# A change to a kernel

A Trainium2 kernel in raw Bass. Each change is traced through the code before it is run; then its result is given, and at the end why.

## The inputs

The reference program's inputs, by name, type and shape:

~~~text
x: float32 [3125, 256]
src: int32 [50000]
dst: int32 [50000]
edge_weight: float32 [50000]
L0_gnn_weight1: float32 [64, 256]
L0_gnn_weight2: float32 [64, 256]
L0_gnn_gamma: float32 [256]
L0_gnn_beta: float32 [256]
L0_ffn_W_gat: float32 [256, 16]
L0_ffn_att_src: float32 [4, 4]
L0_ffn_att_dst: float32 [4, 4]
L0_ffn_b_gat: float32 [16]
L0_ffn_ln_gamma: float32 [16]
L0_ffn_ln_beta: float32 [16]
L0_ffn_W1: float32 [4, 256, 512]
L0_ffn_b1: float32 [4, 512]
L0_ffn_W2: float32 [4, 512, 256]
L0_ffn_b2: float32 [4, 256]
L0_ffn_edge_index: int32 [2, 32768]
L1_gnn_W_qkv: float32 [256, 768]
L1_gnn_b_qkv: float32 [768]
L1_gnn_W_out: float32 [256, 256]
L1_gnn_b_out: float32 [256]
L1_ffn_gate_w: float32 [256, 16]
L1_ffn_gate_b: float32 [16]
L1_ffn_w1: float32 [16, 256, 512]
L1_ffn_b1: float32 [16, 512]
L1_ffn_w2: float32 [16, 512, 256]
L1_ffn_b2: float32 [16, 256]
L1_ffn_gamma: float32 [256]
L1_ffn_beta: float32 [256]
~~~

## The kernel

This version passes the check below. Parts that the changes do not touch are left out, as marked.

~~~python
from contextlib import ExitStack
import concourse.bass as bass
from concourse import mybir
F32 = mybir.dt.float32
BF16 = mybir.dt.bfloat16
I32 = mybir.dt.int32
F16 = mybir.dt.float16
ALU = mybir.AluOpType
ACT = mybir.ActivationFunctionType
AX = mybir.AxisListType.X
P = 128
N = 3125
# ... lines 13 to 31 left out
NI = 4 * IB
GI = 16
NGI = NI // GI
IU = 112
NU = 4 * IU
NGU = NU // GI
# ... lines 38 to 40 left out
KZ = 4
VR = 16
JS, CT, CB = 12, 2, 6
NBK = NGI - 2 * CT
# ... lines 45 to 49 left out
QT = 4
# ... lines 51 to 53 left out
class Count:
    def __init__(self, eng, sem):
        self.eng, self.sem, self.base, self.n, self.start = eng, sem, 0, 0, 0
    def inc(self, ins):
        ins.then_inc(self.sem, 1)
        self.n += 1
    def wait(self):
        if not (isinstance(self.base, int) and self.base + self.n == 0):
# ... lines 62 to 65 left out
    def at(self, i, per):
        if isinstance(i, int) and i == 0:
# ... lines 68 to 72 left out
def loop(eng, trips, body, first=0):
    body(first)
    if trips > first + 1:
        with eng.Fori(first + 1, trips) as i:
            body(i)
def zero(i):
    return isinstance(i, int) and i == 0
def row(tile, t):
    return tile[:, bass.ds(t, 1), :].rearrange("p a d -> p (a d)")
def table_rows(tab):
    return tab.rearrange("(t p) f -> p t f", p=P)
def kernel_body(nc, x, src, dst, edge_weight, g0_w1, g0_w2, g0_gamma, g0_beta, f0_wgat,
# ... lines 85 to 105 left out
        def sem(name):
            own_sems.append(nc.alloc_semaphore(name=name + tag))
            return own_sems[-1]
# ... lines 109 to 112 left out
    def hold(eng, sem, value):
        if isinstance(value, int):
            eng.wait_ge(sem, value)
        else:
            name = str(eng.engine)
            if name not in ticks:
                ticks[name] = top.enter_context(nc.semaphore("tick_" + name.split(".")[-1]))
            eng.wait_ge(sem, value)
            eng.sem_inc(ticks[name], 1)
    with top:
# ... lines 123 to 125 left out
        ones = keep_sb(top, "ones", [P, P])
# ... lines 127 to 142 left out
        def start_phase():
            ctx, sb, ps, sem = phase()
            with ctx:
# ... lines 146 to 148 left out
                with nc.Block() as block:
# ... lines 150 to 154 left out
                    def _(dve):
                        c = Count(dve, made)
                        c.inc(v.memset(X[:, NT - 1, :], 0.0))
                        c.inc(v.memset(ones[:, :], 1.0))
# ... lines 159 to 162 left out
                        for tile, op in ((ident, ALU.is_equal), (upper, ALU.is_ge), (below, ALU.is_lt)):
                            c.seq(v.tensor_scalar(tile[:, :], iota_free[:, :], iota_part[:, :], None, op))
        def items_phase(srcI, dlI, wI, tile_row, key_rows, nbrU, dlN, tile_u, goal_rows, zeros, XN, xn_table):
            ctx, sb, ps, sem = phase()
            with ctx:
# ... lines 168 to 201 left out
                with nc.Block() as block:
# ... lines 203 to 211 left out
                    def _(act):
                        def root(g):
                            act.wait_ge(stats, (g + 1) * GT)
                            a.activation(sd[:, group(g)], mv[:, group(g), 1], ACT.Sqrt, bias=eps_col[:, :]).then_inc(rooted, 1)
# ... lines 216 to 249 left out
                    def _(dve):
# ... lines 251 to 274 left out
                        c.inc(v.tensor_scalar(odds[:, :], ones[:, :], oddf[:, 0:1], None, ALU.mult))
# ... lines 276 to 302 left out
                        for k in range(4):
                            c.inc(v.tensor_scalar(pick[:, k, :], chunk_f[:, :], pc[:, k:k + 1], None, ALU.is_equal))
# ... lines 305 to 312 left out
                        c.inc(v.tensor_copy(srcI[:, :], psI[1][:, 0:NI]))
# ... lines 314 to 328 left out
                        for k in range(4):
                            c.inc(v.tensor_scalar(pick2[:, k, :], chunk_2[:, :], pc[:, k:k + 1], None, ALU.is_equal))
# ... lines 331 to 354 left out
                    def _(pe):
                        pe.wait_ge(below_t, 1)
                        nc.tensor.matmul(psS[:, NT:2 * NT - 1], odds[:, :], under_t[:, :], start=True, stop=True)
                        nc.tensor.matmul(psS[:, 0:NT - 1], ones[:, :], under_t[:, :], start=True, stop=True).then_inc(summed, 1)
                        pe.wait_ge(spread_s, 1)
                        for k in range(4):
                            ins = nc.tensor.matmul(psT[:, k * IB:(k + 1) * IB], ones[0:IB, :], spread[0:IB, k, :], start=True, stop=True)
# ... lines 362 to 372 left out
                        for k in range(4):
                            ins = nc.tensor.matmul(psU[:, k * IU:(k + 1) * IU], ones[0:IU, :], spread2[0:IU, k, :], start=True, stop=True)
# ... lines 375 to 384 left out
        def run_flags(dve, c, dstf, nextf, NJ, keep, pen, cont, tmp):
            c.seq(v.memset(keep[:, 0:1], 0.0))
            c.seq(v.tensor_tensor(keep[:, 1:NJ], dstf[:, 1:NJ], dstf[:, 0:NJ - 1], ALU.is_equal))
            c.seq(v.tensor_scalar(pen[:, :], keep[:, :], 1.0, BIG, ALU.subtract, ALU.mult))
            c.seq(v.tensor_tensor(tmp[:, 0:1], dstf[:, NJ - 1:NJ], nextf[:, :], ALU.is_equal))
# ... lines 390 to 473 left out
        def gnn0_phase(srcI, dlI, wI, tile_row, key_rows, XN, tile_u, goal_rows, H, gam, bet,
                       keyC, lo, hi, carried, first, endrow, none_row, firstrow, pay_out):
            ctx, sb, ps, sem = phase()
            with ctx:
# ... lines 478 to 481 left out
                kb, same = sb("kb", [P, 2, GI, P]), sb("same", [P, 2, GI, P])
                hot = sb("hot", [P, 2, GI, P])
                of_units = lambda t: t.rearrange("p s i e -> p (s i e)")[:, 0:NGU * PW].rearrange("p (g w) -> p g w", w=PW)
                wide, pens = of_units(kb[:, :, :, :]), of_units(same[:, :, :, :])
# ... lines 486 to 500 left out
                psB, psV, psR = ps("psB", [P, 2, QT, P]), ps("psV", [P, 2, 2, D]), ps("psR", [P, 512])
# ... lines 502 to 507 left out
                iotas, onesies, histed, splits, equals, looked, selected, spots, gathered, sorted_, cleared = (
                    sem(n) for n in ("iotas", "onesies", "histed", "splits", "equals", "looked", "selected", "spots", "gathered", "sorted", "cleared"))
                Bs, Vs = sb("Bs", [P, 2, QT, P]), sb("Vs", [P, VR, D])
# ... lines 511 to 516 stand in the diff
                added = [sem(f"added{k}") for k in range(NTAB)]
                ready, chain, built, ranked, weighed, b_done, b_out, expanded, rows_out, placed = (
                    sem(n) for n in ("ready", "chain", "built", "ranked", "weighed", "b_done", "b_out", "expanded", "rows_out", "placed"))
                minus = {(1, 0), (2, 0), (3, 0), (2, 1), (3, 2), (1, 3)}
# ... lines 521 to 526 stand in the diff
                        def keys(m, s, z):
                            at = bass.ds(m * GI + z * (GI // KZ), GI // KZ)
                            sp.dma_start(kb[:, s, z * (GI // KZ):(z + 1) * (GI // KZ), :].rearrange("p i e -> p (i e)"),
                                         key_rows[at, :].rearrange("i e -> (i e)").partition_broadcast(P)).then_inc(kb_in[s], 16)
                        for m in range(2):
                            for z in range(KZ):
                                keys(m, m, z)
                        def sort_keys(k, s):
                            sp.dma_start(keyB[:, s, :, :].rearrange("p j e -> p (j e)"),
                                         sort_tabs[0][bass.ds(k * JS * P, JS * P)].partition_broadcast(P)).then_inc(keyB_in[s], 16)
                        def sort_lows(k, s):
                            sp.dma_start(lowB[:, s, :, :].rearrange("p j e -> p (j e)"),
                                         sort_tabs[1][bass.ds(k * JS * P, JS * P)].partition_broadcast(P)).then_inc(lowB_in[s], 16)
# ... lines 540 to 546 left out
                                    sp.dma_start(Ht[64 * (ra % 2):64 * (ra % 2) + 64, ra // 2, 64 * cb:64 * cb + 64],
                                                 wd[:, 64 * comp:64 * comp + 64]).then_inc(h_in, 16)
                        sp.dma_start(gam[:, :], g0_gamma.rearrange("(m p) -> p m", p=P), allow_slow_non_contiguous=True).then_inc(h_in, 16)
                        sp.dma_start(bet[:, :], g0_beta.rearrange("(m p) -> p m", p=P), allow_slow_non_contiguous=True).then_inc(h_in, 16)
# ... lines 551 to 559 stand in the diff
                                    hold(sp, equals, k - 1)
                                    sort_keys(k, s)
                                    hold(sp, onesies, k)
                                    sort_lows(k + 1, 1 - s)
                        for b in range(1, CT + 1):
                            ahead(b)
                        sp.wait_ge(onesies, 1)
# ... lines 567 to 573 stand in the diff
                        sp.dma_start(pen_tab.rearrange("g p w -> p g w"), pens[:, :, :]).then_inc(pens_out, 16)
                        sp.wait_ge(gates_s, 1)
                        sp.dma_start(gate_tab, gates[:, :, :, :].rearrange("g n h i -> g (n h i)")).then_inc(pens_out, 16)
                        sp.wait_ge(pens_out, 32)
                    @block.vector
                    def _(dve):
                        c = Count(dve, chain)
                        c.inc(v.tensor_scalar(spare[:, :], iota_part[:, :], float(NP), None, ALU.add))
                        c.inc(v.memset(nil[:, :], 0.0))
                        c.seq(v.memset(halves[:, :], 0.5))
# ... lines 584 to 589 stand in the diff
                        c.inc(v.memset(zeroh[:, :], 0.0))
                        c.inc(v.memset(resets[:, :, 1:JS + 1], 1.0))
                        c.inc(v.memset(resets[:, :, 0:1], 0.0))
                        dve.wait_ge(iotas, 1)
                        c.seq(v.tensor_copy(iota_h[:, :], iota_i[:, :]))
                        dve.sem_inc(cleared, 1)
                        def build(k, s, nth):
                            cols = bass.ds(k * JS, JS)
                            hold(dve, lowB_in[s], 16 * nth)
                            v.tensor_scalar(lowT[:, s, :, :].rearrange("p j e -> p (j e)"), lowB[:, s, :, :].rearrange("p j e -> p (j e)"),
                                            iota_part[:, 0:1], None, ALU.is_equal)
                            v.tensor_tensor(onelo[:, s, :, :], iota_free[:, :].unsqueeze(1).broadcast_to([P, JS, P]),
                                            lo[:, cols].unsqueeze(2).broadcast_to([P, JS, P]), ALU.is_equal)
                            v.tensor_tensor(onehi[:, s, :, :], iota_free[:, 0:NH].unsqueeze(1).broadcast_to([P, JS, NH]),
                                            hi[:, cols].unsqueeze(2).broadcast_to([P, JS, NH]), ALU.is_equal).then_inc(onesies, 1)
                        def choose(k, s):
# ... lines 606 to 617 left out
                            if not isinstance(k, int) or k >= 2:
                                hold(dve, gathered, k - 1)
                            for u in range(JS):
                                v.tensor_scalar(hot_row[:, s, u, :], iota_h[:, 0:P], part[:, 0, u:u + 1], None, ALU.is_equal)
                                ins = v.tensor_scalar(hot_col[:, s, u, :], iota_h[:, :], part[:, 1, u:u + 1], carried[:, bass.ds(k * JS + u, 1)],
                                                      ALU.is_equal, ALU.mult)
                            ins.then_inc(spots, 1)
                        def count_on(i, s):
                            m = 2 * i + s
                            c.inc(v.tensor_copy(keyS[:, :], keyC[:, bass.ds(m * JS, JS)]))
# ... lines 628 to 636 left out
                            for u in range(JS):
                                ins = v.scalar_tensor_tensor(junk2[:, u, :], keyB[:, s, u, :], keyS[:, u:u + 1], below[:, :],
                                                             ALU.is_equal, ALU.mult, accum_out=posB[:, u:u + 1])
# ... lines 640 to 650 stand in the diff
                                if u % QT == QT - 1:
                                    ins.then_inc(weighed, 1)
                            hold(dve, ranked, m + 1)
                            c.seq(v.tensor_scalar(lead[:, :], psR[:, 0:GI], rise[:, 0:1], 2.5, ALU.mult, ALU.is_lt))
                            c.seq(v.tensor_tensor(spotf[:, :], off[:, cols], lead[:, :], ALU.mult))
# ... lines 656 to 659 left out
                        def tally(n, s):
                            cols = bass.ds(n * JS, JS)
                            if not isinstance(n, int) or n >= 2:
                                hold(dve, tallied, n - 1)
                            v.tensor_tensor(onelo[:, s, :, :], iota_free[:, :].unsqueeze(1).broadcast_to([P, JS, P]),
                                            lo[:, cols].unsqueeze(2).broadcast_to([P, JS, P]), ALU.is_equal)
                            v.tensor_tensor(onehi[:, s, :, :], iota_free[:, 0:NH].unsqueeze(1).broadcast_to([P, JS, NH]),
                                            hi[:, cols].unsqueeze(2).broadcast_to([P, JS, NH]), ALU.is_equal).then_inc(tallies, 1)
                        def run_starts():
# ... lines 669 to 673 left out
                            c.seq(v.tensor_tensor_scan(scan[:, :], ones[:, 0:NH], tot[:, :], 0.0, ALU.mult, ALU.add))
# ... lines 675 to 692 left out
                        loop(dve, CT, counting)
# ... lines 694 to 710 left out
                        loop(dve, TRIPS, placing, CT)
                        c.end(TRIPS - CT)
# ... lines 713 to 718 left out
                        dve.wait_ge(b_done, NGI * (GI // QT))
                        c.inc(v.memset(gates[:, :, :, :], -BIG))
                        c.inc(v.tensor_copy(start[:, :], tile_u[:, 0:NU:GI]))
                        c.seq(v.tensor_tensor(pens[:, :, 0:P + 1], wide[:, :, 1:P + 2], wide[:, :, 0:P + 1], ALU.is_equal))
# ... lines 723 to 740 left out
                    def _(pe):
                        pe.wait_ge(ready, 1)
# ... lines 743 to 755 left out
                        def look_up(k, s):
                            hold(pe, splits, k + 1)
                            if not isinstance(k, int) or k >= 1:
# ... lines 759 to 768 left out
                        def pairs(b, head, between):
                            def expand(q):
                                hold(pe, b_out, QB * b + q + 1)
                                for h in range(2):
                                    r = 2 * q + h
                                    if not zero(b) or r >= 2:
                                        hold(pe, rows_out, 2 * QB * b + r - 1)
                                    for x in range(2):
                                        u = 2 * r + x
                                        t = pe.value_load(tile_row[0:1, bass.ds(U * b + u, 1)], min_val=0, max_val=NT - 1)
                                        ins = nc.tensor.matmul(psV[:, r % 2, x, :], Bs[:, q % 2, 2 * h + x, :], XN[:, bass.ds(t, 1), :].rearrange("p a d -> p (a d)"),
                                                               start=True, stop=True)
                                    ins.then_inc(expanded, 1)
                            for s in range(2):
                                m = 2 * b + s
# ... lines 784 to 791 stand in the diff
                                    q = s * (GI // QT) + z
                                    hold(pe, weighed, QB * b + q + 1)
                                    if not zero(b) or q >= 2:
                                        hold(pe, b_out, QB * b + q - 1)
                                    for x in range(QT):
                                        u = z * QT + x
                                        ins = nc.tensor.matmul(psB[:, q % 2, x, :], hot[:, s, u, :], same[:, s, u, :], start=True, stop=True)
# ... lines 799 to 807 left out
                        loop(pe, CT, lambda b: pairs(b, lambda b, s: None, batches))
# ... lines 809 to 811 left out
                        nc.tensor.matmul(psL[:, P:P + NH], ones[:, :], counts[:, :], start=True, stop=True).then_inc(summed, 1)
# ... lines 813 to 821 left out
                        loop(pe, TRIPS, lambda b: pairs(b, earlier_blocks, this_block), CT)
                        pe.wait_ge(placed, NGI)
                        look_up(NBK - 1, 1)
                        collect(NBK - 2, 0)
                        pe.wait_ge(b_out, QB * TRIPS)
                        pe.wait_ge(ways_s, 1)
                        for n in range(2):
                            ins = nc.tensor.transpose(psB[0:NGU, 0, n, :], ways[:, n, :], ident[:, :])
                        ins.then_inc(ways_t, 1)
                        collect(NBK - 1, 1)
# ... lines 832 to 837 stand in the diff
                                    r = 2 * q + h
                                    hold(act, expanded, 2 * QB * b + r + 1)
                                    for x in range(2):
                                        u = 2 * r + x
                                        if not zero(b) or u >= VR:
                                            hold(act, added[u % NTAB], 16 * (b * (U // NTAB) + u // NTAB - VR // NTAB + 1))
                                    a.copy(Vs[:, 2 * r % VR:2 * r % VR + 2, :], psV[:, r % 2, :, :]).then_inc(rows_out, 1)
                            for q in range(QB):
                                hold(act, b_done, QB * b + q + 1)
                                if not zero(b) or q >= 2:
                                    hold(act, expanded, 2 * (QB * b + q - 1))
# ... lines 849 to 856 stand in the diff
                        pool.wait_ge(blank, 16 * NTAB * ZP)
                        def body(b):
                            for s in range(2):
                                hold(pool, placed, 2 * b + s + 1)
                                for u in range(GI):
                                    j = s * GI + u
                                    k = j % NTAB
                                    hold(pool, rows_out, U // 2 * b + j // 2 + 1)
                                    if not zero(b) or j >= NTAB:
                                        hold(pool, added[k], 16 * (b * (U // NTAB) + j // NTAB))
                                    pool.indirect_dma_start(out=sum_tabs[k], out_offset=bass.IndirectOffsetOnAxis(ap=spot[:, s, u:u + 1], axis=0),
                                                            in_=Vs[:, j % VR, :], in_offset=None, compute_op=ALU.add).then_inc(added[k], 16)
                        loop(pool, TRIPS, body)
                        for k in range(NTAB):
                            pool.wait_ge(added[k], 16 * (NI // NTAB))
        def sorted_keys(block, sb, ps, sem, first, key_out, keep, pen, cont, src, lows_made):
# ... lines 873 to 888 left out
            def on_vector(dve):
# ... lines 890 to 893 left out
                c.inc(v.tensor_scalar(shift[:, :], iota_free[:, :], lowp[:, 0:1], None, ALU.is_equal))
# ... lines 895 to 899 left out
                c.inc(v.tensor_tensor(hot_row[:, :, :], iota_f[:, 0:P].unsqueeze(1).broadcast_to([P, NT, P]),
                                      part[:, 0, :].unsqueeze(2).broadcast_to([P, NT, P]), ALU.is_equal))
                c.inc(v.tensor_tensor(hot_col[:, :, :], iota_f[:, :].unsqueeze(1).broadcast_to([P, NT, T]),
                                      part[:, 1, :].unsqueeze(2).broadcast_to([P, NT, T]), ALU.is_equal))
# ... lines 904 to 917 left out
                c.seq(v.tensor_scalar(tmp[:, :], iota_part[:, :], float(P - 1), -2.0, ALU.is_equal, ALU.mult))
# ... lines 919 to 937 left out
        def gnn0_dense(H, gam, bet, first, key_out, keep, pen, cont, src, XNT, w_dram, PN, sink):
            ctx, sb, ps, sem = phase()
            with ctx:
# ... lines 941 to 960 left out
                with nc.Block() as block:
# ... lines 962 to 1103 left out
                    def _(act):
# ... lines 1105 to 1114 left out
                        def squash(g):
                            if g >= 2:
                                act.wait_ge(mm2, (g - 1) * GT)
                            for m in range(2):
                                ins = a.activation(tt[:, g % 2, m, :], O1T[:, m, g * GT * P:(g + 1) * GT * P], ACT.Tanh, bias=bia[:, m:m + 1], scale=scl[:, m:m + 1])
                            ins.then_inc(tanhs, 1)
                        def root(g):
                            act.wait_ge(stats, (g + 1) * GT)
                            a.activation(sd[:, group(g)], mv[:, group(g), 1], ACT.Sqrt, bias=eps_col[:, :]).then_inc(rooted, 1)
# ... lines 1124 to 1133 left out
                        a.activation(scl[:, :], col_mv[:, :, 1], ACT.Sqrt, bias=eps_col[:, :]).then_inc(col_sd, 1)
# ... lines 1135 to 1156 left out
        def gat_phase(HG, XNT, b1T, cont, endrow, G):
# ... lines 1158 to 1163 left out
            with ctx:
# ... lines 1165 to 1187 left out
                hidden, acted, rows_out, rows_read = (sem(n) for n in ("hidden", "acted", "rows_out", "rows_read"))
# ... lines 1189 to 1204 left out
                with nc.Block() as block:
                    @block.gpsimd
                    def _(pool):
                        pool.wait_ge(scored, 1)
                        pool.wait_ge(zeroed, 16)
                        for t in range(NT):
                            pool.indirect_dma_start(out=adst_tab, out_offset=bass.IndirectOffsetOnAxis(ap=first2[:, t:t + 1], axis=0),
                                                    in_=HG[:, t, H:2 * H], in_offset=None).then_inc(moved, 16)
                        pool.wait_ge(tabled, 16)
                        pool.indirect_dma_start(out=hd[:, :], out_offset=None, in_=h_tab,
                                                in_offset=bass.IndirectOffsetOnAxis(ap=dst2[:, 0:1], axis=0)).then_inc(first_in, 16)
                        for b in range(NG2 // GB):
                            if b >= GS:
                                pool.wait_ge(got[b % GS], 16 * GB * (b // GS))
                            for j in range(b * GB, (b + 1) * GB):
                                pool.indirect_dma_start(out=ST[:, j, :], out_offset=None, in_=h_tab,
                                                        in_offset=bass.IndirectOffsetOnAxis(ap=src2[:, j:j + 1], axis=0)).then_inc(got[b % GS], 16)
# ... lines 1222 to 1225 left out
                        for t in range(NT):
                            pool.indirect_dma_start(out=own[:, t, :], out_offset=None, in_=gat_tab,
                                                    in_offset=bass.IndirectOffsetOnAxis(ap=endrow[:, t:t + 1], axis=0)).then_inc(own_in, 16)
                    @block.vector
                    def _(dve):
# ... lines 1231 to 1238 left out
                        def one_hots(k):
# ... lines 1240 to 1243 left out
                            c.inc(v.tensor_tensor(hotH[:, k % 2, :, :], iota_free[:, 0:NT].unsqueeze(1).broadcast_to([P, LBN, NT]),
                                                  highf[:, NG2 + k * LBN:NG2 + (k + 1) * LBN].unsqueeze(2).broadcast_to([P, LBN, NT]), ALU.is_equal))
                            c.inc(v.tensor_scalar(hotL[:, k % 2, :, :], lowB[:, k % LSL, :, :], iota_part[:, 0:1], None, ALU.is_equal))
# ... lines 1247 to 1260 left out
                        c.seq(v.tensor_tensor(oh[:, :, :], iota_free[:, :].unsqueeze(1).broadcast_to([P, NT, P]),
                                              cm[:, :].unsqueeze(2).broadcast_to([P, NT, P]), ALU.is_equal))
# ... lines 1263 to 1314 left out
                        c.seq(v.tensor_scalar(eqm[:, :], bc(H), cont[:, :], None, ALU.is_equal))
# ... lines 1316 to 1387 left out
                        for n in range(2):
                            c.seq(v.tensor_reduce(m_[:, n, :], SC[:, :, :], AX, ALU.max))
                            c.seq(v.tensor_tensor(t1[:, :, :], SC[:, :, :], over(m_[:, n, :]), ALU.is_equal))
                            c.seq(v.scalar_tensor_tensor(t1[:, :, :], t1[:, :, :], -float(P), numbers, ALU.mult, ALU.add))
                            c.seq(v.tensor_reduce(first_[:, :], t1[:, :, :], AX, ALU.min))
                            c.seq(v.tensor_tensor(mask[n][:, :, :], t1[:, :, :], over(first_[:, :]), ALU.is_equal))
# ... lines 1394 to 1405 left out
                    def _(pe):
# ... lines 1407 to 1433 left out
                        def down(n):
                            e = n // NG
                            pe.wait_ge(acted, (n + 1) * FC0)
                            for t in range(GT):
# ... lines 1438 to 1442 left out
                                ins.then_inc(rows_out, 1)
                                look_up()
                        def spread_tails():
                            pe.wait_ge(weighed, NLU)
                            pe.wait_ge(diags, 1)
                            nc.tensor.matmul(psL[:, 0, 0:4 * P], ones[:, :], diag[:, 0:4, :].rearrange("p h c -> p (h c)"), start=True, stop=True)
                            nc.tensor.matmul(psL[:, 1, 0:P], ones[:, :], diag[:, H, :], start=True, stop=True).then_inc(spread, 1)
# ... lines 1450 to 1469 left out
                    def _(act):
                        def gelu(n):
                            if n >= 2:
                                act.wait_ge(rows_out, (n - 1) * GT)
                            for f in range(FC0):
                                act.wait_ge(hidden, n * FC0 + f + 1)
                                a.activation(hT[:, n % 2, f, :].rearrange("p (a c) -> p a c", a=2), psH[f % 2][:, :, 0:HN], ACT.Gelu,
                                             bias=b1T[:, n // NG * FC0 + f:n // NG * FC0 + f + 1]).then_inc(acted, 1)
# ... lines 1478 to 1481 left out
                        for n in range(STEPS):
# ... lines 1483 to 1489 left out
                            for t in range(GT):
                                act.wait_ge(rows_out, n * GT + t + 1)
# ... lines 1492 to 1501 left out
                        a.activation(var[:, :], var[:, :], ACT.Sqrt, bias=eps_col[:, :], scale=1.0 / F).then_inc(rooted, 1)
# ... lines 1503 to 1547 left out
        def add_experts_phase(G, table, w_dram, bias, kv, Qs, dlN):
            ctx, sb, ps, sem = phase()
            with ctx:
# ... lines 1551 to 1571 left out
                with nc.Block() as block:
                    @block.sync
                    def _(sp):
# ... lines 1575 to 1583 left out
                        sp.dma_start(bb[:, :], bias.partition_broadcast(P)).then_inc(w_in, 16)
# ... lines 1585 to 1602 left out
                    def _(dve):
# ... lines 1604 to 1624 left out
                        def evacuate(t):
# ... lines 1626 to 1629 left out
                            elif g == 1 and t == g * GT:
# ... lines 1631 to 1659 left out
                    def _(pe):
# ... lines 1661 to 1664 left out
                        def turn_rows(g):
                            for t in tiles(g):
# ... lines 1667 to 1669 left out
                                elif t == 0:
# ... lines 1671 to 1707 left out
                    def _(act):
# ... lines 1709 to 1714 left out
                        def root(g):
                            act.wait_ge(stats, (g + 1) * GT)
                            a.activation(sd[:, group(g)], mv[:, group(g), 1], ACT.Sqrt, bias=eps_col[:, :]).then_inc(rooted, 1)
# ... lines 1718 to 1737 left out
        def gate_phase(SC, E, G, chosen=None, weight=None):
            ctx, sb, ps, sem = phase()
            with ctx:
# ... lines 1741 to 1744 left out
                with nc.Block() as block:
                    @block.vector
                    def _(dve):
# ... lines 1748 to 1750 left out
                        for n in range(2):
                            c.seq(v.tensor_reduce(m[:, n, :], SC[:, :, :], AX, ALU.max))
                            c.seq(v.tensor_tensor(t1[:, :, :], SC[:, :, :], over(m[:, n, :]), ALU.is_equal))
                            c.seq(v.scalar_tensor_tensor(t1[:, :, :], t1[:, :, :], -float(P), numbers, ALU.mult, ALU.add))
                            c.seq(v.tensor_reduce(first[:, :], t1[:, :, :], AX, ALU.min))
                            c.seq(v.tensor_tensor(mask[n][:, :, :], t1[:, :, :], over(first[:, :]), ALU.is_equal))
# ... lines 1757 to 1781 left out
        def dispatch_phase(chosen, token_of, place_of, block_expert, b1T, room, W2r):
# ... lines 1783 to 1785 left out
            with ctx:
# ... lines 1787 to 1807 left out
                with nc.Block() as block:
# ... lines 1809 to 1818 left out
                    def _(pe):
                        pe.wait_ge(marked, 1)
                        nc.tensor.matmul(psTot[:, 0:E * NT], ones[:, :], flat(both[:, :, :]), start=True, stop=True)
# ... lines 1822 to 1831 left out
                    def _(dve):
# ... lines 1833 to 1869 left out
                        for g in range(NG):
# ... lines 1871 to 1874 left out
                            c.inc(v.tensor_tensor(hot_row[:, g % 2, :, :], iota_free[:, :].unsqueeze(1).broadcast_to([P, HB, P]), wide(side(0), P), ALU.is_equal))
                            c.seq(v.tensor_tensor(hot_col[:, g % 2, :, :], iota_free[:, 0:KB].unsqueeze(1).broadcast_to([P, HB, KB]), wide(side(1), KB), ALU.is_equal))
# ... lines 1877 to 1889 left out
        def sparse_experts_phase(block_expert, token_of, place_of, W1r, W2r, b1T, room):
# ... lines 1891 to 1893 left out
            with ctx:
# ... lines 1895 to 1905 left out
                turned, columns, w1_copied, hidden, acted, rows_out, rows_read = (
                    sem(n) for n in ("turned", "columns", "w1_copied", "hidden", "acted", "rows_out", "rows_read"))
                def after(eng, sem_, value):
                    if not isinstance(value, int) or value > 0:
                        hold(eng, sem_, value)
                def there(k):
                    return not isinstance(k, int) or k < KB
                with nc.Block() as block:
                    @block.gpsimd
                    def _(pool):
                        def gather(k):
                            pool.indirect_dma_start(out=xb[:, k % S, :], out_offset=None, in_=xn_tab,
                                                    in_offset=bass.IndirectOffsetOnAxis(ap=token_of[:, k:k + 1], axis=0)).then_inc(x_in[k % S], 16)
                        for k in range(S):
                            gather(k)
                        for k in range(KB):
# ... lines 1922 to 1925 left out
                            pool.indirect_dma_start(out=y_tab, out_offset=bass.IndirectOffsetOnAxis(ap=place_of[:, k:k + 1], axis=0),
# ... lines 1927 to 1934 left out
                    def _(pe):
# ... lines 1936 to 1949 left out
                        def down(k, s):
                            e = pe.value_load(block_expert[0:1, bass.ds(k, 1)], min_val=0, max_val=E3 - 1)
                            hold(pe, acted, k + 1)
                            after(pe, rows_read, k - 1)
                            for f in range(FC3):
                                ins = nc.tensor.matmul(psY[:, s % 2, 0:D], hT[:, s % 2, f, :], W2r[:, f, bass.ds(e, 1), :].rearrange("p a d -> p (a d)"),
                                                       start=(f == 0), stop=(f == FC3 - 1))
                            ins.then_inc(rows_out, 1)
# ... lines 1958 to 1961 left out
                        def body(i):
                            for s in range(S):
                                k = S * i + s
                                if there(k + 1):
                                    up(k + 1, (s + 1) % S)
                                if there(k + 2):
                                    turn(k + 2, (s + 2) % S, i if s + 2 < S else i + 1)
                                down(k, s)
                        loop(pe, PASSES - 1, body)
                        body(PASSES - 1)
                    @block.scalar
                    def _(act):
                        def relu(k, s):
                            e = act.value_load(block_expert[0:1, bass.ds(k, 1)], min_val=0, max_val=E3 - 1)
                            hold(act, hidden, k + 1)
                            after(act, rows_out, k - 1)
                            for f in range(FC3):
                                ins = a.activation(hT[:, s % 2, f, :], psH[:, s % 2, f * P:(f + 1) * P], ACT.Relu, bias=b1T[:, bass.ds(e * FC3 + f, 1)])
                            ins.then_inc(acted, 1)
                        relu(0, 0)
                        def body(i):
                            for s in range(S):
                                if there(S * i + s + 1):
                                    relu(S * i + s + 1, (s + 1) % S)
                        loop(act, PASSES - 1, body)
                        body(PASSES - 1)
                    @block.vector
                    def _(dve):
                        def first_weights(k, s):
                            e = dve.value_load(block_expert[0:1, bass.ds(k, 1)], min_val=0, max_val=E3 - 1)
                            after(dve, hidden, k - 1)
                            v.tensor_copy(w1c[:, s % 2, :, :], W1r[:, :, bass.ds(e, 1), :].rearrange("p c a f -> p c (a f)")).then_inc(w1_copied, 1)
# ... lines 1994 to 2007 left out
                        def body(i):
                            for s in range(S):
                                k = S * i + s
                                if there(k + 2):
                                    first_weights(k + 2, (s + 2) % S)
                                    spread(k + 2, (s + 2) % S)
                                e = dve.value_load(block_expert[0:1, bass.ds(k, 1)], min_val=0, max_val=E3 - 1)
                                hold(dve, rows_out, k + 1)
                                if not zero(i):
                                    hold(dve, y_out[s], 16 * i)
                                v.tensor_tensor(yb[:, s, :], psY[:, s % 2, 0:D], b2s[:, bass.ds(e, 1), :].rearrange("p a d -> p (a d)"), ALU.add).then_inc(rows_read, 1)
                        loop(dve, PASSES - 1, body)
                        body(PASSES - 1)
        def combine_phase(weight):
            ctx, sb, ps, sem = phase()
            with ctx:
# ... lines 2024 to 2033 left out
                with nc.Block() as block:
# ... lines 2035 to 2054 left out
                    def _(dve):
# ... lines 2056 to 2071 left out
                        def scale(g):
# ... lines 2073 to 2084 left out
                        for g in range(NG):
                            if g + 1 < NG:
                                mix(g + 1)
                            scale(g)
# ... lines 2089 to 2092 left out
                    def _(act):
                        for g in range(NG):
                            act.wait_ge(stats, (g + 1) * GT)
                            a.activation(sd[:, group(g)], mv[:, group(g), 1], ACT.Sqrt, bias=eps_col[:, :]).then_inc(rooted, 1)
                            act.wait_ge(offset, g + 1)
                            for t in tiles(g):
                                a.activation(Y[:, t, :], Y[:, t, :], ACT.Identity, bias=back[:, t:t + 1], scale=rs[:, t:t + 1]).then_inc(normed, 1)
        def attention_phase(nbrU, dlN, tile_u, Qs, acc):
# ... lines 2101 to 2104 left out
            HP, RING, LAG = GI // QU, 2 * GI // QU, 5
            TRIPS = NGU // 2
            AW = H * C1
            ctx, sb, ps, sem = phase()
            with ctx:
# ... lines 2110 to 2124 left out
                staged, chain, squared, hots, evac, expanded, q_read, scored = (
                    sem(n) for n in ("staged", "chain", "squared", "hots", "evac", "expanded", "q_read", "scored"))
# ... lines 2127 to 2130 left out
                def began(b, off):
                    return not isinstance(b, int) or RING * b + off >= 0
                def later(n, least):
                    return not isinstance(n, int) or n >= least
                with nc.Block() as block:
                    @block.gpsimd
                    def _(pool):
                        def body(b):
                            for s in range(2):
                                if not zero(b):
                                    hold(pool, weighed, RING * (b - 1) + HP * s + 1)
                                nc.gpsimd.tensor_copy(iS[:, s, :], nbrU[:, bass.ds((2 * b + s) * GI, GI)]).then_inc(staged, 1)
                                hold(pool, staged, 2 * b + s + 1)
                                for j in range(HP):
                                    k = HP * s + j
                                    if j and not zero(b):
                                        hold(pool, weighed, RING * (b - 1) + k + 1)
                                    q = RING * b + k
                                    if zero(b) and k >= 3:
                                        pool.wait_ge(q_read, k - 2)
                                    for u in range(QU * j, QU * j + QU):
                                        if not zero(b) and u % QU == 2:
                                            hold(pool, q_read, q - 1)
                                        pool.indirect_dma_start(out=KV[:, s, u, :], out_offset=None, in_=kv_tab,
                                                                in_offset=bass.IndirectOffsetOnAxis(ap=iS[:, s, u:u + 1], axis=0)).then_inc(kv_in[k], 16)
                        loop(pool, TRIPS, body)
                    @block.sync
                    def _(sp):
                        def lows(g, s):
                            sp.dma_start(lowB[:, s, :, :].rearrange("p j e -> p (j e)"), low_tab[bass.ds(g * GI * P, GI * P)].partition_broadcast(P)).then_inc(low_in[s], 16)
                        for s in range(2):
                            lows(s, s)
                        def body(b):
                            for s in range(2):
                                g = 2 * b + s
                                if not zero(b):
                                    hold(sp, args, 2 * (g - 1))
                                    hold(sp, starred, 2 * (g - 2) + 1)
                                sp.dma_start(pen[:, s, :], pen_tab[bass.ds(g, 1), :, :].rearrange("a p w -> p (a w)")).then_inc(pen_in[s], 16)
                                sp.dma_start(gate[:, s, :, :, :].rearrange("p n h i -> p (n h i)"), gate_tab[bass.ds(g, 1), :]).then_inc(pen_in[s], 16)
                                hold(sp, evac, HP * (g + 1))
                                lows(g + 2, s)
                        loop(sp, TRIPS, body)
                        for s in range(2):
                            sp.wait_ge(low_in[s], 16 * (TRIPS + 1))
                    @block.vector
                    def _(dve):
# ... lines 2178 to 2225 left out
                        def tiles_of(b, k):
                            q = RING * b + k - LAG - 1
                            return [dve.value_load(tile_u[0:1, bass.ds(QU * q + 2 * x, 1)], min_val=0, max_val=NT - 1) for x in range(2)]
                        def regroup(b, k, t):
# ... lines 2230 to 2232 left out
                            else:
# ... lines 2234 to 2237 left out
                                tile = acc[:, bass.ds(t, 1), :].rearrange("p a (h c) -> p (a h) c", h=H)
# ... lines 2239 to 2282 left out
                        def body(b):
                            c.at(b, PER)
                            for k in range(RING):
                                step(b, k)
                            if c.n < PER:
                                dve.sem_inc(chain, PER - c.n)
                                c.n = PER
                        loop(dve, TRIPS, body)
                        c.end(TRIPS)
                        for k in range(LAG + 1):
                            step(TRIPS, k, False)
# ... lines 2294 to 2299 left out
                    def _(pe):
                        def expand(b, k):
# ... lines 2302 to 2305 left out
                            for x in range(QU):
                                if x % 2 == 0:
                                    t = pe.value_load(tile_u[0:1, bass.ds(QU * q + x, 1)], min_val=0, max_val=NT - 1)
                                ins = nc.tensor.matmul(psQ[:, (k + 1) % 2, x * D:(x + 1) * D], hotT[:, (k + 1) % 2, x * P:(x + 1) * P],
                                                       Qs[:, bass.ds(t, 1), :].rearrange("p a d -> p (a d)"), start=True, stop=True)
# ... lines 2311 to 2323 left out
                        def step(b, k, new=True):
# ... lines 2325 to 2344 left out
                            if past and j == 0:
                                hold(pe, carried, 2 * g)
                                for n in range(2):
                                    ins = nc.tensor.matmul(psM[:, 3 * P + n:3 * P + n + 1], turned[0:1, n, :, :].rearrange("p i h -> p (i h)"), ones[0:1, 0:1],
# ... lines 2349 to 2351 left out
                        def body(b):
                            for k in range(RING):
                                step(b, k)
# ... lines 2355 to 2358 left out
                    def _(act):
                        def one_hots(b, k):
                            n, at = RING * b + k + 1, (k + 1) % RING * QU
                            slot, nth = (k + 1) // HP % 2, (n // RING if isinstance(n, int) else b + (k + 1) // RING) + 1
# ... lines 2363 to 2365 left out
                            a.activation(awayT[:, :], lowB[:, slot, (k + 1) % HP, :], ACT.Square, bias=iota_part[:, 0:1]).then_inc(squared, 1)
# ... lines 2367 to 2370 left out
                            for x in range(QU):
                                a.activation(away[:, x, :], iota_free[:, :], ACT.Square, bias=dlN[:, bass.ds(QU * n + x, 1)]).then_inc(squared, 1)
# ... lines 2373 to 2375 left out
                            a.activation(hotT[:, (k + 1) % 2, :], awayT[:, :], ACT.Relu, bias=ones[:, 0:1], scale=-1.0).then_inc(evac, 1)
                            hold(act, squared, (QU + 1) * (n + 1))
                            a.activation(hot[:, at:at + QU, :], away[:, :, :], ACT.Relu, bias=ones[:, 0:1], scale=-1.0).then_inc(hots, 1)
                        def cut_node(b, k):
                            o = 1 - k // HP
                            hold(act, pen_in[o], 32 * (b if o else b + 1))
                            a.activation(star[:, 1, :], iota_free[0:H, :], ACT.Square, bias=pen[0:H, o, PW - 1:PW]).then_inc(starred, 1)
                            hold(act, starred, 2 * (2 * b + k // HP) - 1)
                            a.activation(star[:, 0, :], star[:, 1, :], ACT.Relu, bias=ones[0:H, 0:1], scale=-1.0).then_inc(starred, 1)
# ... lines 2385 to 2402 left out
                        def exponents(b, k):
# ... lines 2404 to 2406 left out
                            a.activation(fac[:, :], fac[:, :], ACT.Exp, scale=SCALE).then_inc(fac_out, 1)
# ... lines 2408 to 2442 left out
                        def body(b):
                            for k in range(RING):
                                step(b, k)
# ... lines 2446 to 2448 left out
        def finish_phase(agg, SC, W1r, W2r):
# ... lines 2450 to 2452 left out
            with ctx:
# ... lines 2454 to 2468 left out
                with nc.Block() as block:
# ... lines 2470 to 2582 left out
                    def _(act):
# ... lines 2584 to 2598 left out
                        def root(g):
                            act.wait_ge(stats, (g + 1) * GT)
                            a.activation(sd[:, group(g)], mv[:, group(g), 1], ACT.Sqrt, bias=eps_col[:, :]).then_inc(rooted, 1)
# ... lines 2602 to 2614 left out
        with i_ctx:
# ... lines 2616 to 2620 left out
            with f_ctx:
# ... lines 2622 to 2629 left out
                with h_ctx:
# ... lines 2631 to 2634 left out
                    with g_ctx:
                        srcI, dlI, wI = (keep_sb(g_ctx, n, [P, NI]) for n in ("srcI", "dlI", "wI"))
# ... lines 2637 to 2694 left out
~~~

## The check

Each version is built for the chip and then run in the instruction-level simulator with its race detector on. The run must end, and the outputs must be finite and agree with the reference within bounds. A version can fail by a data race, a semaphore race, a deadlock, NaN or inf, wrong values, a read of memory that it has not written, or a refusal by the build. The simulator fills memory that was never written with NaN and refuses most reads of bytes that still belong to an earlier tile.

## Change 1, to the kernel above

~~~diff
--- before.py
+++ after.py
@@ -511,6 +511,7 @@
                 fall, rise, spare = sb("fall", [P, 1]), sb("rise", [P, 1]), sb("spare", [P, 1])
                 powers, halves, nil = sb("powers", [P, P]), sb("halves", [P, P]), sb("nil", [P, P])
                 off = sb("off", [P, NI])
+                squared = sem("squared")
                 lead, spotf = sb("lead", [P, GI]), sb("spotf", [P, GI])
                 spot = sb("spot", [P, 2, GI], I32)
                 kb_in = [sem("kb_in0"), sem("kb_in1")]
@@ -521,6 +522,7 @@
                 TRIPS = NGI // 2
                 U = 2 * GI
                 QB = U // QT
+                QG = GI // QT
                 with nc.Block() as block:
                     @block.sync
                     def _(sp):
@@ -551,9 +553,9 @@
                         def ahead(b):
                             for s in range(2):
                                 m = 2 * b + s
-                                hold(sp, built, m - 1)
+                                hold(sp, built, QG * (m - 1))
                                 for z in range(KZ):
-                                    hold(sp, rows_out, GI // 2 * (m - 2) + GI // 2 // KZ * z + 1)
+                                    hold(sp, rows_out, GI // 2 * (m - 2) + z + 1)
                                     keys(m, s, z)
                                 if not isinstance(b, int):
                                     k = m - 2 * CT
@@ -567,7 +569,7 @@
                         sort_lows(2, 0)
                         with sp.Fori(CT + 1, TRIPS) as b:
                             ahead(b)
-                        sp.wait_ge(built, NGI)
+                        sp.wait_ge(built, QG * NGI)
                         for i in range(GI):
                             sp.dma_start(wide[8 * i:8 * i + 8, :, :], bass.AP(goal_rows.tensor, i * P, ((0, 8), (GI * P, NGU), (1, P + 2)))).then_inc(wide_in, 16)
                         sp.wait_ge(pens_s, 1)
@@ -584,6 +586,7 @@
                         c.seq(v.tensor_tensor_scan(powers[:, :], halves[:, :], nil[:, :], 2.0 ** 64, ALU.mult, ALU.add))
                         c.inc(v.tensor_tensor(halves[:, :], powers[:, :], ident[:, :], ALU.mult))
                         c.seq(v.tensor_scalar(off[:, :], srcI[:, :], spare[:, 0:1], None, ALU.subtract))
+                        c.inc(v.tensor_scalar(srcI[:, :], srcI[:, :], -1.0, None, ALU.mult))
                         c.seq(v.tensor_reduce(fall[:, :], halves[:, :], AX, ALU.add))
                         c.seq(v.reciprocal(rise[:, :], fall[:, :]))
                         dve.sem_inc(ready, 1)
@@ -640,11 +643,9 @@
                             ins.then_inc(equals, 1)
                         def pairs(b, s):
                             m = 2 * b + s
-                            hold(dve, kb_in[s], 16 * KZ * (b + 1))
                             if not zero(b):
                                 hold(dve, b_done, (m - 1) * (GI // QT))
                             cols = bass.ds(m * GI, GI)
-                            v.tensor_tensor(same[:, s, :, :], kb[:, s, :, :], srcI[:, cols].unsqueeze(2).broadcast_to([P, GI, P]), ALU.is_equal).then_inc(built, 1)
                             for u in range(GI):
                                 at = bass.ds(m * GI + u, 1)
                                 ins = v.tensor_scalar(hot[:, s, u, :], iota_free[:, :], dlI[:, at], wI[:, at], ALU.is_equal, ALU.mult)
@@ -784,8 +785,9 @@
                                 if s or not zero(b):
                                     hold(pe, placed, m)
                                 head(b, s)
-                                hold(pe, built, m + 1)
                                 for u in range(GI):
+                                    if u % QT == 0:
+                                        hold(pe, built, QG * m + u // QT + 1)
                                     ins = nc.tensor.matmul(psR[:, u:u + 1], same[:, s, u, :], fall[:, :], start=True, stop=True)
                                 ins.then_inc(ranked, 1)
                                 for z in range(GI // QT):
@@ -832,6 +834,13 @@
                         nc.tensor.matmul(psP[:, 0:T], zeroh[:, 0:P], zeroh[:, :], start=False, stop=True).then_inc(sorted_, 1)
                     @block.scalar
                     def _(act):
+                        def equals_of(m, s, nth, z):
+                            hold(act, kb_in[s], 16 * KZ * nth)
+                            for u in range(QT * z, QT * (z + 1)):
+                                a.activation(same[:, s, u, :], kb[:, s, u, :], ACT.Square, bias=srcI[:, bass.ds(m * GI + u, 1)]).then_inc(squared, 1)
+                            part_ = same[:, s, QT * z:QT * (z + 1), :]
+                            hold(act, squared, QT * (QG * m + z + 1))
+                            a.activation(part_, part_, ACT.Relu, bias=ones[:, 0:1], scale=-1.0).then_inc(built, 1)
                         def body(b):
                             def rows(q):
                                 for h in range(2):
@@ -849,8 +858,17 @@
                                 a.copy(Bs[:, q % 2, :, :], psB[:, q % 2, :, :]).then_inc(b_out, 1)
                                 if q:
                                     rows(q - 1)
+                                for z in ((0,), (1,), (2, 3), ())[q % QG]:
+                                    if q < QG:
+                                        equals_of(2 * b + 1, 1, b + 1, z)
+                                    elif not isinstance(b, int) or b < TRIPS - 1:
+                                        equals_of(2 * b + 2, 0, b + 2, z)
                             rows(QB - 1)
-                        loop(act, TRIPS, body)
+                        act.wait_ge(ready, 1)
+                        for z in range(QG):
+                            equals_of(0, 0, 1, z)
+                        loop(act, TRIPS - 1, body)
+                        body(TRIPS - 1)
                     @block.gpsimd
                     def _(pool):
                         nc.gpsimd.iota(iota_i[:, :], pattern=[[1, T]], base=0, channel_multiplier=0).then_inc(iotas, 1)
~~~

### Trace

**Step 1. The diff, hunk by hunk.**
- 511: new semaphore `squared`.
- 521: new constant `QG = GI // QT` = 4.
- 551: in `ahead`, `built` targets are scaled by QG (guards `kb`), and the `rows_out` offset per `z` goes from 2z+1 to z+1.
- 567: the final `built` wait becomes `QG * NGI`.
- 584: `srcI` is negated in place on Vector before `ready`.
- 640: Vector drops its `kb_in` wait and the `is_equal` that wrote `same`.
- 784: PE waits for `built` once per four `psR` columns.
- 832 and 849: Scalar gains `equals_of` (Square, then Relu, into `same`), a prologue, and a peeled last trip.

**Step 2. Is `off` computed from the positive `srcI`, and is the negation finished before Scalar reads it?**
`c.seq(v.tensor_scalar(off..., srcI...))` stands just before `c.inc(v.tensor_scalar(srcI[:, :], srcI[:, :], -1.0...))`. The body of `seq` is left out. Its use (`c.seq(v.memset(halves...))`, then a scan reading `nil` and `halves`) shows an increment followed by a wait on everything counted so far. So `off` is complete before the overwrite. The negation is counted, and the next `c.seq(v.tensor_reduce(fall...))` waits for it too. `dve.sem_inc(ready, 1)` comes later, and Scalar starts with `act.wait_ge(ready, 1)`. This ordering is closed.

Does another reader still want the positive `srcI`? The printed readers in this phase are `off` and the old equality. `count_on` uses `keyC`. `srcI` is an argument only of the items phase and this one. Calls in lines 2637 to 2694 are left out.

**Step 3. Values.**
Square gives (kb + (−src))². Relu with bias 1 and scale −1 gives max(0, 1 − d²). For whole-number ids, d = 0 gives 1 and |d| ≥ 1 gives 0. The affine is one fused multiply-add in fp32, as the Trainium skill's page on ScalarE states, so the difference of whole ids is exact. That page lists square at a 1 ULP budget, and at d = ±1 the Relu would clip to 0 or a tiny residue. The attention phase builds its one-hots from the same Square and Relu pair. Both operands are SBUF fp32, and the bias is a [128,1] column, so they are legal.

**Step 4. Does Relu read finished squares?**
Each `equals_of` issues 4 Squares, each incrementing `squared`, then holds for `QT * (QG * m + z + 1)`. For m=0, z=0 that is 4; m=0, z=3 gives 16; m=1, z=0 gives 20; m=5, z=2 gives 92. Calls run in strict m, z order: the prologue does m=0, trip b does m=2b+1 at q=0,1,2 and, in each trip but the last, m=2b+2 at q=4,5,6. The tuple `(2, 3)` gives two calls at q%4=2, and `()` gives none at 3, so each trip but the last adds 8 `built` and 32 `squared`. Scalar's read after write is covered by a completion semaphore.

**Step 5. Can Scalar overwrite `same` while PE reads it?**
Slot 0, m=2b+2, is first written at q=4 of trip b, after `hold(act, b_done, QB * b + q + 1)` = 8b+5. Groups q=0..3, the last readers of slot 0, are then complete, since matmuls complete in program order. The `psR` matmuls of that m are earlier. Slot 1, m=2b+1, is written at q=0 after `b_done` ≥ 8b+1, which covers q=4..7 of trip b−1. For b=0 no reader precedes. The line incrementing `b_done` is left out, but its per-q count matches the holds. This closes.

**Step 6. Does PE read finished `same`?**
At u=0,4,8,12 it waits for QG·m+1..4. For m=0: 1,2,3,4. For m=1: 5..8. Each value matches a Relu covering columns 4z..4z+3. The later `psB` matmuls come after all four. `psR` is still guarded by `placed`.

**Step 7. Is `kb` reused safely?**
`ahead` loads m after `built` ≥ 4(m−1), meaning m−2 is fully built. For m=2 that is 4; for m=3 it is 8. Relu follows all its Squares, so the reads of `kb` are finished. Scalar waits for `kb_in[s]` ≥ 64·nth: m=0 nth 1, m=2b+1 nth b+1, m=2b+2 nth b+2. These are full totals, and the next round cannot begin before the matching `built`, so no later DMA can fill the count. The wide load waits for 4·NGI, and the printed totals give exactly 4·NGI. `pens` overlays `same`, but Vector waits for `b_done` at its final value, which follows the last PE read.

**Step 8. Can the new placement deadlock?**
Scalar at trip b, q=4 needs keys of 2b+2, whose `rows_out` holds go up to 16b+4. By then `rows(3)` has run and the count is 16b+8, so it passes. With the old offset z=3 the target would be 16b+7, also reachable. `built` ≥ 4(2b+1) is met before trip b. At trip b, q=0 it needs keys of 2b+1: `rows_out` ≤ 16(b−1)+12, while trip b−1 ended at 16b; `built` ≥ 8b is met at the end of trip b−1's q=6.

PE's s=1 part needs `built` for 2b+1, produced at q=0..2. Of PE's work in this trip, those steps need only s=0 groups and `expanded` from `expand(0)` and `expand(1)`. The calls of `expand` are left out; the old Scalar body needed the same ones in the same order.

**Step 9. The sorting waits in SP.**
Keys of 2b+2 also lie behind `hold(sp, onesies, k)` with k=2b−3, that is `build(2b−4)`. Trip b handles blocks 2b−4 and 2b−3 (`m = 2 * i + s`, loop starting at CT). Scalar at q=4 has seen `b_done` 8b+5, so Vector is already inside `pairs(b, 1)`, beyond step s=0. In trip 1, keys of m=4 belong to `ahead(2)`, which stands before `sp.wait_ge(onesies, 1)`. In trip 2, keys of m=6 need `onesies` ≥ 1, from `build(0)`. The placing order is left out; nothing printed makes `build` depend on Scalar's later groups.

**Step 10. The loop split and removed waits.**
`loop(act, TRIPS - 1, body)` runs 0..TRIPS−2, and `body(TRIPS - 1)` skips the next-trip equals by its integer test. No m = NGI is touched. Vector's removed `kb_in` wait guarded only the removed read. `hot` keeps its `b_done` hold, and `cols` is still used by `off`.

**Step 11. Weighing.**
No fault was followed to a failure. The riskiest access is Scalar's early write of `same[:, 0]` for m=2b+2 during trip b, closed by `hold(act, b_done, QB * b + q + 1)`. The remaining doubt lies in unseen readers of `srcI` and the unseen Vector order. The forecast is that the version passes.

Verdict before the run: it passes the check (chance of passing: 85 in 100).

### Result

The version passed the check. It also gave the right result on a Trainium2 chip.

## Why change 1 passed

A near version deadlocked:

~~~text
DeadlockException: Deadlock detected!
simulate(): machine quiescent with 20 timeline(s) still parked — deadlock:
  core 0 I-2506: parked on SemWait { wait: SyncWait { sync_type: semaphore, id: 145, ant_name: Some("rows_out_5"), wait_mode: sem_ge_imm, wait_value: Some(7), wait_reg: None }, receive_overhead_ns: 12 }
  core 0 I-5499: parked on SemWait { wait: SyncWait { sync_type: semaphore, id: 131, ant_name: Some("kb_in0_5"), wait_mode: sem_ge_imm, wait_value: Some(128), wait_reg: None }, receive_overhead_ns: 8 }
[cut]
~~~

From that version to this one:

~~~diff
--- before.py
+++ after.py
@@ -556,5 +556,5 @@
                                 hold(sp, built, QG * (m - 1))
                                 for z in range(KZ):
-                                    hold(sp, rows_out, GI // 2 * (m - 2) + GI // 2 // KZ * z + 1)
+                                    hold(sp, rows_out, GI // 2 * (m - 2) + z + 1)
                                     keys(m, s, z)
                                 if not isinstance(b, int):
@@ -857,10 +857,11 @@
                                     hold(act, expanded, 2 * (QB * b + q - 1))
                                 a.copy(Bs[:, q % 2, :, :], psB[:, q % 2, :, :]).then_inc(b_out, 1)
-                                if q < QG:
-                                    equals_of(2 * b + 1, 1, b + 1, q)
-                                elif not isinstance(b, int) or b < TRIPS - 1:
-                                    equals_of(2 * b + 2, 0, b + 2, q - QG)
                                 if q:
                                     rows(q - 1)
+                                for z in ((0,), (1,), (2, 3), ())[q % QG]:
+                                    if q < QG:
+                                        equals_of(2 * b + 1, 1, b + 1, z)
+                                    elif not isinstance(b, int) or b < TRIPS - 1:
+                                        equals_of(2 * b + 2, 0, b + 2, z)
                             rows(QB - 1)
                         act.wait_ge(ready, 1)
~~~

The danger is a circle between Scalar and SP. Scalar itself increments `rows_out`, and SP's key loads wait on it, while `equals_of` makes Scalar wait for those loads.

The near version ran `equals_of(2 * b + 2, 0, b + 2, q - QG)` before `rows(q - 1)`. At b=0, q=4 only `rows(0)` to `rows(2)` had run, so `rows_out` was 6. SP's last load for m=2 (z=3) needed 8·0 + 2·3 + 1 = 7. The message shows `rows_out_5` at wait value 7 and `kb_in0_5` at 128 = 16·4·2. These are likely SP and Scalar, each needing the other; the message does not name the engines.

This version runs `rows(q - 1)` first, so the count is 8 when `equals_of` waits, and `+ z + 1` lowers the highest target to 4. By these counts either edit alone breaks this circle (not run). For m=2b+1 at q=0 the target is 16b−4 against 16b already counted.

The lower target does not expose `kb`: `hold(sp, built, QG * (m - 1))` requires every block through m−2 to be built. The rule is in the code: an engine must not wait on loads gated by a count that it raises only later.

The trace in hindsight. The forecast was right. Step 8 decided it: 16b+4 against 16b+8, with 16b+7 also reachable. One number there is false: "`built` ≥ 8b is met at the end of trip b−1's q=6". It is met at q=2 of that trip: 4 + 8(b−1) + 4 = 8b; q=6 gives 8b+4. The conclusion stands.

Step 11 ranks the early write of `same` as riskiest; the near run shows the key-load circle was at least as close.

Steps 2 (`seq`, other readers of `srcI`), 5 (the `b_done` increment), 8 (`expand` calls) and 9 (placing order) rested on left-out lines. The result settles these doubts for the checked run.

To carry over. When work moves onto an engine that also raises the semaphore gating that work's loads, count its increments issued before the new wait and compare them with the highest target of the loads, at the first trip and at the slot switch.
